# A change to a kernel

A Trainium2 kernel in raw Bass. Each change is traced through the code before it is run; then its result is given, and at the end why.

## The kernel

This version passes the check below. Parts that the changes do not touch are left out, as marked.

~~~python
# ... lines 1 to 10 stand in the diff
C = 128
T = 56
KEYS = 1500
H = 16
DH = C // H
PAIRS = H // 2
ROWS = 2 * T
KC = 125
KCH = KEYS // KC
SB = 3
SW = KEYS // SB
TB = KCH // SB
# ... lines 23 to 28 stand in the diff
ROPE = 32
RANK = 16
KD = RANK + ROPE
THETA = 100000.0
E = 8
I0 = 64
F1 = 512
FB = F1 // C
def chunks_of(tokens):
    w = 8 * T if tokens % (8 * T) == 0 else 2 * T
    return w, tokens // w
def phase_semaphores(nc, ctx, ph):
    mine = []
    def sem(name):
        mine.append(nc.alloc_semaphore(ph + name))
        return mine[-1]
# ... lines 45 to 49 left out
def norm_phase(nc, res, src_gate, want_rms, ph):
    XT, XN, UPD = res["XT"], res["XN"], res["UPD"]
    tokens = res["tokens"]
    W, N = chunks_of(tokens)
    with ExitStack() as ctx:
        sem = phase_semaphores(nc, ctx, ph)
        sb = lambda n, s: ctx.enter_context(nc.sbuf_tensor(ph + n, s, F32))
# ... lines 57 to 76 left out
        def cols(n):
            return slice(n * W, n * W + W)
        @block.tensor
        def _(pe):
            for n in range(N):
# ... lines 82 to 85 left out
                pe.matmul(mean_ps[n % 2][:, 0:W], res["avg"][:, :], XT[:, cols(n)], start=True, stop=True).then_inc(mean_done, 1)
# ... lines 87 to 96 left out
        def _(act):
            for n in range(N):
                act.wait_ge(dev_ready, n + 1)
                if n >= 2:
                    act.wait_ge(ms_done if want_rms is not None else var_done, n - 1)
                act.activation(sq[:, n % 2, :], dev[:, n % 2, :], ACT.Square).then_inc(sq_ready, 1)
                act.wait_ge(var_done, n + 1)
                if n >= 2:
                    act.wait_ge(rrms_ready if want_rms is not None else rstd_ready, n - 1)
                act.activation(sd[:, n % 2, :], var_ps[n % 2][:, 0:W], ACT.Sqrt, bias=res["eps"][:, 0:1]).then_inc(sd_ready, 1)
                if want_rms is not None:
                    act.wait_ge(xn_ready, n + 1)
                    act.activation(sq[:, n % 2, :], XN[:, cols(n)], ACT.Square).then_inc(sq2_ready, 1)
                    act.wait_ge(ms_done, n + 1)
                    act.activation(sd[:, n % 2, :], ms_ps[n % 2][:, 0:W], ACT.Sqrt, bias=res["eps"][:, 0:1]).then_inc(sd2_ready, 1)
        @block.vector
        def _(dve):
            for n in range(N):
                if src_gate is not None:
                    dve.scalar_tensor_tensor(XT[:, cols(n)], UPD[:, cols(n)], src_gate, XT[:, cols(n)], ALU.mult, ALU.add).then_inc(x_ready, 1)
# ... lines 117 to 120 left out
                dve.tensor_tensor(dev[:, n % 2, :], XT[:, cols(n)], mean_ps[n % 2][:, 0:W], ALU.subtract).then_inc(dev_ready, 1)
# ... lines 122 to 124 left out
                dve.tensor_tensor(XN[:, cols(n)], dev[:, n % 2, :], sd[:, n % 2, :], ALU.mult).then_inc(xn_ready, 1)
                if want_rms is not None:
# ... lines 127 to 129 left out
                    dve.wait_ge(rrms_ready, n + 1)
                    dve.scalar_tensor_tensor(out[:, cols(n)], XN[:, cols(n)], w, sd[:, n % 2, :], ALU.mult, ALU.mult).then_inc(h_ready, 1)
def load_phase(nc, res, ins, ph):
    with ExitStack() as ctx:
        sem = phase_semaphores(nc, ctx, ph)
        loaded = sem("loaded")
# ... lines 136 to 154 stand in the diff
    tokens = res["tokens"]
    masked = mask is not None
    W, N = chunks_of(tokens)
    with ExitStack() as ctx:
# ... lines 159 to 165 stand in the diff
        wo = sb("wo", [C, C])
# ... lines 167 to 183 stand in the diff
        o_sel = sb("o_sel", [ROWS, PAIRS, 2 * DH])
        o_nrm = sb("o_nrm", [ROWS, PAIRS, 2 * DH])
        oT = sb("oT", [C, ROWS])
        score_ps = pb("score_ps", [C, SB, 512])
        pT_ps = pb("pT_ps", [C, SB, 512])
        pv_ps = pb("pv_ps", [C, 512])
        misc_ps = pb("misc_ps", [C, 512])
# ... lines 191 to 202 stand in the diff
        s_taken = sem("s_taken")
        live_ready = sem("live_ready")
        nb_ready = sem("nb_ready")
        p_ready = sem("p_ready")
        pT_done = sem("pT_done")
        pT_ready = sem("pT_ready")
# ... lines 209 to 217 left out
        out_taken = sem("out_taken")
        block = ctx.enter_context(nc.Block())
        def over_batches(eng, batch):
            pairs = B // 2
            def pair(i, first, last):
                batch(i, 0, first, False)
                batch(i, 1, False, last)
            pair(0, True, pairs == 1)
            if pairs > 2:
                with eng.Fori(1, pairs - 1) as i:
                    pair(i, False, False)
            if pairs > 1:
                pair(pairs - 1, False, True)
        def early(i):
            return isinstance(i, int) and i == 0
        @block.sync
# ... lines 234 to 276 stand in the diff
                if u < SB:
                    mm = pe.matmul(misc_ps[:, 0:SW], wk[:, :], ctxT[:, s, u * SW:(u + 1) * SW], start=True, stop=True)
                else:
                    for jj in range(VJ):
# ... lines 281 to 294 stand in the diff
                pe.wait_ge(p_ready, n + 1)
# ... lines 296 to 302 stand in the diff
                if t == 0 and not first:
                    pe.wait_ge(pv_taken, 2 * b)
                if t == 4:
                    pe.wait_ge(pv_taken, 2 * b + 1)
                for j in range(KCH):
                    g = j % 4
                    mm = pe.matmul(pv_ps[32 * g:32 * g + 32, (t % 4) * ROWS:(t % 4 + 1) * ROWS], vx[:, s, j, t, :], pT[:, t % 2, j * ROWS:(j + 1) * ROWS], start=(j < 4), stop=(j >= KCH - 4))
                mm.then_inc(pv_done, 1)
            def select(b):
                pe.wait_ge(pv_taken, 2 * b + 2)
                for t in range(PAIRS):
                    mm = pe.matmul(misc_ps[0:ROWS, t * 2 * DH:(t + 1) * 2 * DH], pv_sb[:, t // 4, (t % 4) * ROWS:(t % 4 + 1) * ROWS], res["groupsum"][:, :], start=True, stop=True)
                mm.then_inc(sel_done, 1)
            def turn(b):
                pe.wait_ge(onrm_ready, b + 1)
                pe.transpose(misc_ps[:, 0:ROWS], o_nrm[:, :, :].rearrange("r p d -> r (p d)"), res["ident"][0:ROWS, 0:ROWS]).then_inc(oT_done, 1)
            def project(b):
                pe.wait_ge(oT_ready, b + 1)
                pe.matmul(misc_ps[:, 0:T], wo[:, :], oT[:, 0:T], start=True, stop=False)
                pe.matmul(misc_ps[:, 0:T], wo[:, :], oT[:, T:ROWS], start=False, stop=True).then_inc(out_done, 1)
# ... lines 323 to 334 stand in the diff
                            pe.wait_ge(osel_ready, b)
# ... lines 336 to 341 stand in the diff
                        transposes(b - 1, t + PAIRS - 2, False)
                    if t >= 3:
                        values(b, s, t - 3, first)
                    elif not first:
                        values(b - 1, 1 - s, t + PAIRS - 3, False)
# ... lines 347 to 354 stand in the diff
                            turn(b - 1)
                        else:
                            project(b - 1)
# ... lines 358 to 371 stand in the diff
                transposes(b, t, False)
                values(b, 1, t - 1, False)
            values(b, 1, PAIRS - 1, False)
            pe.wait_ge(out_taken, b)
            select(b)
            turn(b)
            project(b)
        @block.scalar
        def _(act):
# ... lines 381 to 391 stand in the diff
                act.wait_ge(pT_done, n + 1)
# ... lines 393 to 408 stand in the diff
        @block.vector
        def _(dve):
            def take_scores(b, s, t, first):
                n = PAIRS * b + t
                col = slice(t % 4, t % 4 + 1)
                dve.wait_ge(s_done, n + 1)
                if not (first and t < 2):
                    dve.wait_ge(p_ready, n - 1)
                out3 = s_sb[:, t % 2, :].rearrange("r (k w) -> r k w", k=SB)
                if masked:
                    if t == 0:
                        dve.wait_ge(mask_ready, b + 1)
                    dve.memset(carrier[:, :], 0.0)
                    m3 = maskb[:, s, :].bitcast(F32).rearrange("r (k w) -> r k w", k=SB)
                    dve.tensor_tensor_reduce(out3, score_ps[0:ROWS, :, 0:SW], m3, 1.0, -3.0e38, ALU.add, ALU.max, mx[:, col]).then_inc(s_taken, 1)
                    dve.wait_ge(s_taken, n + 1)
                    dve.tensor_scalar(live[:, col], mx[:, col], MASKED / 2, None, ALU.is_gt).then_inc(live_ready, 1)
                    dve.wait_ge(live_ready, n + 1)
                    dve.scalar_tensor_tensor(nb[:, col], mx[:, col], -1.0, live[:, col], ALU.mult, ALU.mult).then_inc(nb_ready, 1)
                else:
                    dve.tensor_scalar(out3, score_ps[0:ROWS, :, 0:SW], 1.0, None, ALU.mult, ALU.max, accum_out=mx[:, col]).then_inc(s_taken, 1)
                    dve.wait_ge(s_taken, n + 1)
                    dve.tensor_scalar(nb[:, col], mx[:, col], -1.0, None, ALU.mult).then_inc(nb_ready, 1)
# ... lines 432 to 438 stand in the diff
                    for jj in range(VJ):
                        ins = dve.tensor_tensor(vx[:, s, j + jj, :, 0:2 * DH], misc_ps[0:KC, jj * C:(jj + 1) * C].rearrange("k (p d) -> k p d", d=2 * DH), vb, ALU.add)
                    ins.then_inc(kv_ready, 1)
            def take_pv(b, half):
                dve.wait_ge(pv_done, PAIRS * b + 4 * half + 4)
                dve.tensor_copy(pv_sb[:, half, :], pv_ps[:, 0:4 * ROWS]).then_inc(pv_taken, 1)
            def normalise(b, s):
# ... lines 446 to 448 left out
                own = res["rowsel"][0:ROWS, :].unsqueeze(1).to_broadcast([ROWS, PAIRS, 2 * DH])
                dve.tensor_tensor(o_sel[:, :, :], misc_ps[0:ROWS, 0:C].rearrange("r (p d) -> r p d", d=2 * DH), own, ALU.mult).then_inc(osel_ready, 1)
                dve.wait_ge(recip_ready, b + 1)
                dve.wait_ge(osel_ready, b + 1)
                dve.tensor_tensor(o_nrm[:, :, :], o_sel[:, :, :], rrow[:, :].unsqueeze(2).to_broadcast([ROWS, PAIRS, 2 * DH]), ALU.mult).then_inc(onrm_ready, 1)
            def take_turned(b):
                dve.wait_ge(oT_done, b + 1)
                dve.tensor_copy(oT[:, :], misc_ps[:, 0:ROWS]).then_inc(oT_ready, 1)
            def take_out(b):
                dve.wait_ge(out_done, b + 1)
                dve.tensor_scalar(UPD[:, bass.ds(b * T, T)], misc_ps[:, 0:T], bias[:, 2:3], None, ALU.add).then_inc(out_taken, 1)
            def batch(i, s, first, last):
                b = 2 * i + s
                for t in range(PAIRS):
                    take_scores(b, s, t, first)
                    if not last and t < 2 * SB:
                        take_kv(b + 1, 1 - s, t)
                    if not first:
                        if t == 2:
                            take_pv(b - 1, 1)
                        elif t == 3:
                            normalise(b - 1, 1 - s)
                        elif t == 4:
                            take_turned(b - 1)
                        elif t == 5:
                            take_out(b - 1)
                    if t == 6:
                        take_pv(b, 0)
# ... lines 477 to 483 stand in the diff
            over_batches(dve, batch)
            take_pv(B - 1, 1)
            normalise(B - 1, 1)
            take_turned(B - 1)
            take_out(B - 1)
def rms_phase(nc, res, src, dst, w, ph):
    W, N = chunks_of(res["tokens"])
    with ExitStack() as ctx:
        sem = phase_semaphores(nc, ctx, ph)
        sq = ctx.enter_context(nc.sbuf_tensor(ph + "sq", [C, N, W], F32))
        sd = ctx.enter_context(nc.sbuf_tensor(ph + "sd", [C, N, W], F32))
        ms_ps = ctx.enter_context(nc.psum_tensor(ph + "ms", [C, N, 512], F32))
# ... lines 496 to 500 left out
        block = ctx.enter_context(nc.Block())
        @block.tensor
        def _(pe):
            for n in range(N):
# ... lines 505 to 507 left out
        def _(act):
            for n in range(N):
                act.activation(sq[:, n, :], src[:, n * W:(n + 1) * W], ACT.Square).then_inc(sq_ready, 1)
            for n in range(N):
                act.wait_ge(ms_done, n + 1)
                act.activation(sd[:, n, :], ms_ps[:, n, 0:W], ACT.Sqrt, bias=res["eps"][:, 0:1]).then_inc(sd_ready, 1)
        @block.vector
        def _(dve):
            for n in range(N):
# ... lines 517 to 519 left out
                dve.scalar_tensor_tensor(dst[:, n * W:(n + 1) * W], src[:, n * W:(n + 1) * W], w, sd[:, n, :], ALU.mult, ALU.mult).then_inc(dst_ready, 1)
class Steps:
    def __init__(self, eng, sem):
        self.eng, self.sem, self.n = eng, sem, 0
    def __call__(self, ins):
        self.n += 1
        ins.then_inc(self.sem, 1)
# ... lines 527 to 536 left out
def moe_phase(nc, res, w, ph):
    HN, UPD = res["HN"], res["UPD"]
    tokens = res["tokens"]
    NT = tokens // ROWS
    W, N = chunks_of(tokens)
    G = E // 2 + 1
    units = [(n, q) for n in range(N) for q in range(G)]
    with ExitStack() as ctx:
        sem = phase_semaphores(nc, ctx, ph)
        sb = lambda n, s, d=F32: ctx.enter_context(nc.sbuf_tensor(ph + n, s, d))
        pb = lambda n, s: ctx.enter_context(nc.psum_tensor(ph + n, s, F32))
# ... lines 548 to 588 left out
        def _(sp):
            for dst, src in weights:
                sp.dma_start(dst[tuple(slice(None) for _ in dst.shape)], src).then_inc(w_dma, 16)
        @block.tensor
        def _(pe):
            pe.wait_ge(w_dma, NW)
            for t in range(NT):
                mm = pe.matmul(r_ps[0:ROWS, t * E:(t + 1) * E], HN[:, t * ROWS:(t + 1) * ROWS], wgate[:, :], start=True, stop=True)
            mm.then_inc(logits_done, 1)
# ... lines 598 to 604 left out
            for k, (n, q) in enumerate(units):
# ... lines 606 to 613 left out
                for tt in range(W // ROWS):
# ... lines 615 to 618 left out
                    mm = pe.transpose(c_ps[0:m, k % 2, tt * ROWS:(tt + 1) * ROWS], wide, res["ident"][0:ROWS, 0:ROWS])
                mm.then_inc(c_done, 1)
# ... lines 621 to 624 left out
        def _(pool):
            pool.wait_ge(comb_ready, 1)
            for t in range(NT):
                pool.tensor_copy(comb_wide[:, t, :].rearrange("r (e i) -> r e i", i=I0), comb[:, t, :].unsqueeze(2).to_broadcast([ROWS, E + 1, I0])).then_inc(wide_ready, 1)
        @block.scalar
        def _(act):
            act.wait_ge(max_off, 1)
            act.activation(probs[:, :, :], probs[:, :, :], ACT.Exp).then_inc(exp_ready, 1)
# ... lines 633 to 639 left out
        def _(dve):
# ... lines 641 to 646 left out
            dve.tensor_tensor(probs[:, :, :], probs[:, :, :], each(stat[:, :]), ALU.subtract).then_inc(max_off, 1)
# ... lines 648 to 657 left out
            dve.tensor_tensor(comb[:, :, 0:E], probs[:, :, :], each(stat[:, :]), ALU.mult).then_inc(comb_ready, 1)
            def take(n):
                dve.wait_ge(y_done, (n + 1) * G)
                cols = slice(n * W, (n + 1) * W)
                dve.tensor_tensor(UPD[:, cols], UPD[:, cols], y_ps[:, 0:W], ALU.add).then_inc(y_taken, 1)
            for k, (n, q) in enumerate(units):
# ... lines 664 to 667 left out
                dve.tensor_tensor(hid[0:m, k % 2, :], sg[0:m, k % 2, :], u_ps[0:m, k % 2, 0:W], ALU.mult).then_inc(hu_ready, 1)
                dve.wait_ge(hu_ready, k + 1)
                dve.wait_ge(c_done, k + 1)
                dve.tensor_tensor(hid[0:m, k % 2, :], hid[0:m, k % 2, :], c_ps[0:m, k % 2, 0:W], ALU.mult).then_inc(hid_ready, 1)
# ... lines 672 to 674 left out
def expert_ffn_phase(nc, res, w, ph):
    XN, UPD = res["XN"], res["UPD"]
    tokens, B = res["tokens"], res["B"]
    W, N = chunks_of(tokens)
    BW = W // T
    with ExitStack() as ctx:
        sem = phase_semaphores(nc, ctx, ph)
        sb = lambda n, s, d=F32: ctx.enter_context(nc.sbuf_tensor(ph + n, s, d))
        pb = lambda n, s: ctx.enter_context(nc.psum_tensor(ph + n, s, F32))
# ... lines 684 to 701 left out
        part = sb("part", [C, 2, W])
# ... lines 703 to 723 left out
        def _(sp):
            for dst, src in small + [(w1, w["w1"]), (w2, w["w2"])]:
                sp.dma_start(dst[tuple(slice(None) for _ in dst.shape)], src).then_inc(w_dma, 16)
# ... lines 727 to 732 left out
        def _(pe):
# ... lines 734 to 744 left out
            def down(n, e, first):
# ... lines 746 to 748 left out
                for f in range(FB):
                    mm = pe.matmul(y_ps[:, e % 2, 0:W], w2[:, e, f, :], hs[:, e % 2, f, :], start=(f == 0), stop=(f == FB - 1))
# ... lines 751 to 774 left out
        def _(dve):
# ... lines 776 to 791 left out
            dve.tensor_tensor(diag[:, :, :], comb[:, :].unsqueeze(2).to_broadcast([B, E, B]), res["ident"][0:B, 0:B].unsqueeze(1).to_broadcast([B, E, B]), ALU.mult).then_inc(diag_ready, 1)
# ... lines 793 to 795 left out
            def chunk(n, first):
                cols = bass.ds(n * W, W)
# ... lines 798 to 812 left out
def store_phase(nc, res, gate, out, ph):
    XT, UPD = res["XT"], res["UPD"]
    W, N = chunks_of(res["tokens"])
    with ExitStack() as ctx:
        sem = phase_semaphores(nc, ctx, ph)
# ... lines 818 to 821 left out
        def _(dve):
            for n in range(N):
                cols = slice(n * W, (n + 1) * W)
# ... lines 825 to 831 left out
def self_attention_phase(nc, res, w, ph):
    XN, HN, UPD = res["XN"], res["HN"], res["UPD"]
    NT = res["B"] // 2
    Q = 2 * NOPE + 2 * ROPE
    with ExitStack() as ctx:
        sem = phase_semaphores(nc, ctx, ph)
        sb = lambda n, s, d=F32: ctx.enter_context(nc.sbuf_tensor(ph + n, s, d))
        pb = lambda n, s: ctx.enter_context(nc.psum_tensor(ph + n, s, F32))
# ... lines 840 to 857 left out
        s_sb = sb("s_sb", [C, 2, HF * T])
# ... lines 859 to 875 left out
        q_ready = sem("q_ready")
# ... lines 877 to 879 left out
        s_done = sem("s_done")
# ... lines 881 to 887 left out
        pT_done = sem("pT_done")
# ... lines 889 to 892 left out
        out_taken = sem("out_taken")
# ... lines 894 to 912 left out
        def _(pool):
# ... lines 914 to 916 left out
            def tile(i, s):
# ... lines 918 to 921 left out
                for twice in range(2):
                    ins = pool.tensor_copy(hs2[:, s, :, twice, :], src)
                ins.then_inc(hs_ready, 1)
                pool.wait_ge(rot_k, 2 * n + 2)
                if not first(i):
                    pool.wait_ge(s_done, n - 1)
                for b in range(2):
                    for hh in range(2):
                        half = slice(64 * hh, 64 * hh + 64)
                        pool.tensor_tensor(kblk[half, s, b, hh * T:hh * T + T], tck[half, b * T:b * T + T], tsk[half, b * T:b * T + T], ALU.add).then_inc(k_ready, 1)
                pool.wait_ge(k_ready, 4 * n + 4)
                for half in range(2):
                    pool.wait_ge(rot_b, 2 * n + half + 1)
                    g = 4 * (1 - half)
                    pool.tensor_tensor(qp[:, s, g:g + 4, 0:ROWS], tc_[:, half, :, :], ts_[:, half, :, :], ALU.add).then_inc(q_ready, 1)
            over_tiles(pool, tile)
        @block.tensor
        def _(pe):
# ... lines 940 to 942 left out
            for p in range(PAIRS):
                g = 32 * (p % 4)
                mm = pe.matmul(u_ps[g:g + 32, (p // 4) * C:(p // 4 + 1) * C], wkvb[:, p, :], wo[:, p, :], start=True, stop=True)
            mm.then_inc(fold_done, 1)
            pe.wait_ge(folded, 2)
            def turn(i, s):
                n = 2 * i + s
                pe.wait_ge(p_ready, n + 1)
                for p in range(PAIRS):
                    mm = pe.transpose(proj_ps[0:ROWS, p // 4, (p % 4) * C:(p % 4 + 1) * C], s_sb[:, s, p * ROWS:(p + 1) * ROWS], res["ident"][:, :])
                mm.then_inc(pT_done, 1)
            def project(i, s, turned):
                n = 2 * i + s
                tokens = HN[:, bass.ds(n * ROWS, ROWS)]
                for half in range(2):
# ... lines 958 to 962 left out
                    for k, wt in enumerate((wcos, wsin)):
                        for pp in range(4):
                            mm = pe.matmul(proj_ps[:, bank + k, pp * ROWS:(pp + 1) * ROWS], wt[:, 4 * (1 - half) + pp, :], tokens, start=True, stop=True)
                    mm.then_inc(proj_done, 1)
                    if half == 0:
# ... lines 968 to 972 left out
                        for b in range(2):
                            mm = pe.matmul(key_ps[0:ROWS, 256 + b * 2 * RANK:256 + (b + 1) * 2 * RANK], hs2[:, s, b, :, :].rearrange("c a t -> c (a t)"), wlat[:, :], start=True, stop=True)
                        mm.then_inc(key_done, 1)
            def scores(i, s):
                n = 2 * i + s
                pe.wait_ge(q_ready, 2 * n + 2)
                pe.wait_ge(k_ready, 4 * n + 4)
                if not (first(i) and s == 0):
                    pe.wait_ge(s_taken, n)
                for p in range(PAIRS):
                    for b in range(2):
                        mm = pe.matmul(s_ps[64 * b:64 * b + 64, p // 4, (p % 4) * ROWS:(p % 4 + 1) * ROWS], qp[:, s, p, b * T:b * T + 64], kblk[:, s, b, :], start=True, stop=True)
                mm.then_inc(s_done, 1)
            def finish(i, s, lat):
                n = 2 * i + s
                pe.wait_ge(pT_ready, n + 1)
                if not (first(i) and s == 0):
                    pe.wait_ge(out_taken, n)
                for pg in range(2):
                    for b in range(2):
                        for g in range(4):
                            p = 4 * pg + g
                            mm = pe.matmul(u_ps[32 * g:32 * g + 32, pg * ROWS + b * T:pg * ROWS + b * T + T], latb[:, s, b, :], pT[:, s, p * C + 64 * b:p * C + 64 * b + T], start=True, stop=True)
                mm.then_inc(u_done, 1)
                pe.wait_ge(u_ready, n + 1)
                for pg in range(2):
                    mm = pe.matmul(u_ps[:, 256:256 + ROWS], wout[:, pg, :], uT[:, s, pg * ROWS:(pg + 1) * ROWS], start=(pg == 0), stop=(pg == 1))
                mm.then_inc(out_done, 1)
# ... lines 1001 to 1018 left out
        def _(act):
            def exps(i, s):
                n = 2 * i + s
                act.wait_ge(sub_ready, n + 1)
                act.activation(s_sb[:, s, :], s_sb[:, s, :], ACT.Exp, scale=float(NOPE + ROPE) ** -0.5).then_inc(e_ready, 1)
            def take_turned(i, s):
                n = 2 * i + s
                act.wait_ge(pT_done, n + 1)
                if not first(i):
                    act.wait_ge(u_done, n - 1)
                act.activation(pT[:, s, :].rearrange("r (k w) -> r k w", k=2), proj_ps[0:ROWS, 0:2, :], ACT.Copy).then_inc(pT_ready, 1)
            def take_u(i, s):
# ... lines 1031 to 1034 left out
                act.activation(uT[:, s, :], u_ps[:, 0:2 * ROWS], ACT.Copy).then_inc(u_ready, 1)
# ... lines 1036 to 1052 left out
        def _(dve):
# ... lines 1054 to 1059 left out
            def rotate(i, s, half):
                n = 2 * i + s
                dve.wait_ge(proj_done, 2 * n + half + 1)
                if not (first(i) and s == 0):
                    dve.wait_ge(q_ready, 2 * n - 1 + half)
                for k, (dst, done) in enumerate(((tc_, rot_a), (ts_, rot_b))):
                    src = proj_ps[:, 2 * (1 - half) + k, 0:4 * ROWS].rearrange("c (m t) -> c m t", t=T)
                    dve.tensor_tensor(dst[:, half, :, :].rearrange("c p (b t) -> c (p b) t", t=T), src, table(k, 8), ALU.mult).then_inc(done, 1)
            def keys(i, s):
# ... lines 1069 to 1072 left out
                for k, dst in enumerate((tck, tsk)):
                    src = key_ps[:, k * ROWS:(k + 1) * ROWS].rearrange("c (b t) -> c b t", t=T)
                    dve.tensor_tensor(dst[:, :].rearrange("c (b t) -> c b t", t=T), src, table(k, 2), ALU.mult).then_inc(rot_k, 1)
                if not first(i):
                    dve.wait_ge(u_done, n - 1)
                for b in range(2):
                    dve.tensor_tensor(latb[:, s, b, :], key_ps[0:ROWS, 256 + b * 2 * RANK:256 + (b + 1) * 2 * RANK], latsel[:, :], ALU.mult).then_inc(lat_ready, 1)
            def softmax_front(i, s):
                n = 2 * i + s
                s3 = s_sb[:, s, :].rearrange("q (h t) -> q h t", t=T)
                dve.wait_ge(s_done, n + 1)
                if not first(i):
                    dve.wait_ge(pT_done, n - 1)
                dve.tensor_tensor(s_sb[:, s, :].rearrange("q (k h t) -> q k h t", k=2, t=T), s_ps[:, :, 0:4 * ROWS].rearrange("q k (h t) -> q k h t", t=T),
                                  causal[:, :].unsqueeze(1).unsqueeze(1).to_broadcast([C, 2, 8, T]), ALU.add).then_inc(s_taken, 1)
# ... lines 1088 to 1090 left out
                dve.tensor_tensor(s3, s3, mx[:, s, :].unsqueeze(2).to_broadcast([C, HF, T]), ALU.subtract).then_inc(sub_ready, 1)
            def softmax_back(i, s):
# ... lines 1093 to 1095 left out
                dve.tensor_reduce(rs[:, s, :], s3, AX.X, ALU.add).then_inc(sum_ready, 1)
# ... lines 1097 to 1099 left out
                dve.tensor_tensor(s3, s3, rs[:, s, :].unsqueeze(2).to_broadcast([C, HF, T]), ALU.mult).then_inc(p_ready, 1)
            def take_out(i, s):
                n = 2 * i + s
                dve.wait_ge(out_done, n + 1)
                cols = bass.ds(n * ROWS, ROWS)
                dve.tensor_tensor(UPD[:, cols], u_ps[:, 256:256 + ROWS], XN[:, cols], ALU.add).then_inc(out_taken, 1)
# ... lines 1106 to 1123 left out
def constants_self_attention():
# ... lines 1125 to 1135 left out
    for base in (0, 64):
        causal[base:base + T] = np.where(np.tril(np.ones((T, T), bool)), 0.0, -1.0e30)
    r = np.arange(ROWS)
    latsel = (r[:, None] // T == np.arange(2 * RANK)[None, :] // RANK).astype(f32)
    return {"tabs": tabs, "causal": causal, "latsel": latsel}
def lay_out_self_attention(Wq, Wkva, Wkvb, Wo):
    D = NOPE + ROPE
    q = Wq.reshape(C, PAIRS, 2, D)
    swap = np.arange(ROPE) ^ 1
    z = lambda *s: np.zeros(s, np.float32)
# ... lines 1146 to 1150 left out
    wqn = q[..., :NOPE].transpose(2, 3, 1, 0).reshape(2 * NOPE, PAIRS, C)
    kvb = Wkvb.reshape(RANK, PAIRS, 2, NOPE)
    wkvb = z(2, NOPE, PAIRS, 2, RANK)
    for h in range(2):
        wkvb[h, :, :, h, :] = kvb[:, :, h, :].transpose(2, 1, 0)
    wo = Wo.reshape(PAIRS, 2, D, C)[:, :, :NOPE].transpose(1, 2, 0, 3).reshape(2 * NOPE, PAIRS, C)
    lat = Wkva[:, :RANK]
    c = np.ascontiguousarray
    return {"wcos": c(wcos.reshape(C, PAIRS + 1, C)), "wsin": c(wsin.reshape(C, PAIRS + 1, C)), "wqn": c(wqn), "wkvb": c(wkvb.reshape(2 * NOPE, PAIRS, 2 * RANK)),
# ... lines 1160 to 1170 stand in the diff
    up = lambda a, s: np.ascontiguousarray(np.concatenate([pair(a), np.concatenate([s[0], z], 1)[:, None]], 1))
    down = np.concatenate([Wd.reshape(E // 2, C, C).transpose(1, 0, 2), np.concatenate([sWd[0], z.T], 0)[:, None]], 1)
    return {"wg": up(Wg, sWg), "wu": up(Wu, sWu), "wd": np.ascontiguousarray(down)}
def build_program(nc, aps, out, B):
    tokens = B * T
    with ExitStack() as ctx:
# ... lines 1177 to 1184 stand in the diff
        xattn_phase(nc, res, {k: aps[k + "_0"] for k in ("qwT", "kwT", "vwT", "owT", "bias", "vb")} | {"ctxT": aps["ctxT"]}, aps["mask"], "p2_")
        norm_phase(nc, res, gate(0), (res["rmsw"][:, 0:1], res["HN"]), "p3_")
        self_attention_phase(nc, res, aps, "p4_")
        rms_phase(nc, res, res["UPD"], res["HN"], res["rmsw"][:, 1:2], "p5_")
        moe_phase(nc, res, aps, "p6_")
        norm_phase(nc, res, gate(2), None, "p7_")
        xattn_phase(nc, res, {k: aps[k + "_1"] for k in ("qwT", "kwT", "vwT", "owT", "bias", "vb")} | {"ctxT": aps["ctxT"]}, None, "p8_")
        norm_phase(nc, res, gate(1), None, "p9_")
        expert_ffn_phase(nc, res, aps, "p10_")
        store_phase(nc, res, gate(3), out, "p11_")
def lay_out(a):
    c = np.ascontiguousarray
    a = {k: np.asarray(v) for k, v in a.items()}
    B = a["x"].shape[0]
    o = {"xT": c(a["x"].reshape(B * T, C).T), "ctxT": c(a["ctx_1024"].transpose(0, 2, 1)), "mask": a["mask_BxSxS2_if1"]}
    o["gates"] = c(np.broadcast_to(np.concatenate([a["g_xattn"], a["g_ffn"]])[None, :], (C, 4)))
    for layer, names in ((0, ("qw", "kw", "vw", "ow", "qb", "kb", "vb", "ob")), (1, ("Wq", "Wk", "Wv", "Wo", "bq", "bk", "bv", "bo"))):
        qw, kw, vw, ow, qb, kb, vb, ob = (a[f"L{layer}_xattn_{n}"] for n in names)
        for n, m in (("qwT", qw), ("kwT", kw), ("vwT", vw), ("owT", ow)):
            o[f"{n}_{layer}"] = c(m.T)
        o[f"bias_{layer}"] = c(np.stack([qb, kb, ob], 1))
        o[f"vb_{layer}"] = c(np.broadcast_to(vb, (C, C)))
    f = lambda n: a["L0_ffn_" + n]
    o["rmsw"] = c(np.stack([f("w_ln1"), f("w_ln2")], 1))
    o |= lay_out_self_attention(f("Wq"), f("Wkva"), f("Wkvb"), f("Wo"))
    o |= lay_out_experts0(f("Wg"), f("Wu"), f("Wd"), f("sWg"), f("sWu"), f("sWd"))
    o["wgate"] = f("Wgate")
    o["ebias"] = c(np.broadcast_to(f("expert_bias"), (ROWS, E)))
    o["iota"] = c(np.broadcast_to(np.arange(E, dtype=np.float32), (ROWS, E)))
    f = lambda n: a["L1_ffn_" + n]
    o["wr"] = f("Wr")
    o["iota1"] = c(np.broadcast_to(np.arange(E, dtype=np.float32), (C, E)))
    o["w1"] = c(f("W1").transpose(1, 0, 2))
    o["w2"] = c(f("W2").reshape(E, FB, C, C).transpose(2, 0, 1, 3))
    o["b1"] = c(f("b1").reshape(E, FB, C).transpose(2, 0, 1))
    o["b2"] = c(f("b2").T)
    return o | constants_xattn() | constants_self_attention()
def kernel(**inputs):
    import concourse.bacc as bacc
    from concourse.bass_utils import run_bass_kernel_spmd
    arrays = lay_out(inputs)
    B = arrays["ctxT"].shape[0]
# ... lines 1227 to 1232 left out
~~~

## The check

Each version is built for the chip and then run in the instruction-level simulator with its race detector on. The run must end, and the outputs must be finite and agree with the reference within bounds. A version can fail by a data race, a semaphore race, a deadlock, NaN or inf, wrong values, a read of memory that it has not written, or a refusal by the build. The simulator fills memory that was never written with NaN and refuses most reads of bytes that still belong to an earlier tile. The race detector takes semaphore waits and drains, with what follows from them, as order. Queue order serves between TensorE's matmuls and transposes, except in the row-tile case below; on another engine it does not order a compute instruction's write after an earlier compute instruction's read, whatever the distance. It also counts as data races, when nothing orders them, two engines on one PSUM bank and 32-partition quadrant, reads included; two matmuls from different row tiles of one tiling mode into one bank and quadrant; and two Pool instructions in which different Q7 cores both read or both write the same 16 partitions, the cores being counted from each operand's start partition. A wait on an engine's compute instruction covers its earlier compute instructions. Most reads of SBUF or PSUM bytes last written under another tensor's name are refused, padding included.

## Change 1, to the kernel above

~~~diff
--- before.py
+++ after.py
@@ -1,10 +1,12 @@
 from contextlib import ExitStack
+import ml_dtypes
 import numpy as np
 import concourse.bass as bass
 from concourse import mybir
 F32 = mybir.dt.float32
 I32 = mybir.dt.int32
 U32 = mybir.dt.uint32
+BF16 = mybir.dt.bfloat16
 ALU = mybir.AluOpType
 ACT = mybir.ActivationFunctionType
 AX = mybir.AxisListType
@@ -23,6 +25,9 @@
 VB = 3
 VJ = KCH // VB
 MASKED = -1.0e9
+Q_PART = (0, 0, 1, 1, 0, 2)
+K_PART = (0, 1, 0, 1, 2, 0)
+SLOTS = len(Q_PART)
 EPS = 1e-5
 HF = 16
 NOPE = 32
@@ -136,19 +141,20 @@
         made = sem("made")
         block = ctx.enter_context(nc.Block())
         todo = [(res["XT"], ins["xT"]), (res["gates"], ins["gates"]), (res["ident"], ins["ident"]),
-                (res["headsel"], ins["headsel"]), (res["rowsel"], ins["rowsel"]), (res["groupsum"], ins["groupsum"]), (res["rmsw"], ins["rmsw"])]
+                (res["slothead"], ins["slothead"]), (res["rowsel"], ins["rowsel"]), (res["groupsum"], ins["groupsum"]), (res["rmsw"], ins["rmsw"])]
         @block.sync
         def _(sp):
             for dst, src in todo:
                 sp.dma_start(dst[:, :], src).then_inc(loaded, 16)
-            sp.wait_ge(loaded, 16 * len(todo))
+            sp.dma_start(res["qsel"][:, :, :, :], ins["qsel"]).then_inc(loaded, 16)
+            sp.wait_ge(loaded, 16 * (len(todo) + 1))
         @block.vector
         def _(dve):
             dve.memset(res["avg"][:, :], 1.0 / C).then_inc(made, 1)
             dve.memset(res["eps"][:, :], EPS).then_inc(made, 1)
         @block.scalar
         def _(act):
-            act.wait_ge(loaded, 16 * len(todo))
+            act.wait_ge(loaded, 16 * (len(todo) + 1))
             act.activation(res["gates"][:, :], res["gates"][:, :], ACT.Tanh).then_inc(made, 1)
 def xattn_phase(nc, res, w, mask, ph):
     XN, UPD, B = res["XN"], res["UPD"], res["B"]
@@ -159,7 +165,8 @@
         sem = phase_semaphores(nc, ctx, ph)
         sb = lambda n, s, d=F32: ctx.enter_context(nc.sbuf_tensor(ph + n, s, d))
         pb = lambda n, s: ctx.enter_context(nc.psum_tensor(ph + n, s, F32))
-        qT = sb("qT", [C, tokens])
+        q32 = sb("q32", [C, tokens])
+        qpart = sb("qpart", [C, 3, tokens], BF16)
         wq = sb("wq", [C, C])
         wk = sb("wk", [C, C])
         wv = sb("wv", [C, C])
@@ -167,17 +174,20 @@
         bias = sb("bias", [C, 3])
         vbias = sb("vbias", [C, C])
         ctxT = sb("ctxT", [C, 2, KEYS])
-        kT = sb("kT", [C, 2, KEYS])
-        qblk = sb("qblk", [C, 2, H, T])
+        kpart = sb("kpart", [C, 3, KEYS], BF16)
+        krest = sb("krest", [C, 2, SW])
+        kpack = sb("kpack", [SLOTS * 2 * DH, 2, PAIRS, KEYS], BF16)
+        qpack = sb("qpack", [SLOTS * 2 * DH, 2, PAIRS, 2, T], BF16)
         vx = sb("vx", [KC, 2, KCH, PAIRS, 32])
         maskb = sb("maskb", [ROWS, 2, KEYS], I32 if masked else F32) if masked else None
         s_sb = sb("s_sb", [ROWS, 2, KEYS])
-        p_sb = sb("p_sb", [ROWS, 4, KEYS])
+        p_sb = sb("p_sb", [ROWS, 2, KEYS])
         pT = sb("pT", [KC, 2, KCH * ROWS])
         mx = sb("mx", [ROWS, 4])
         live = sb("live", [ROWS, 4])
         nb = sb("nb", [ROWS, 4])
         carrier = sb("carrier", [ROWS, 1])
+        pool_carrier = sb("pool_carrier", [C, 1])
         rowsum = sb("rowsum", [ROWS, 2, PAIRS])
         rrow = sb("rrow", [ROWS, PAIRS])
         pv_sb = sb("pv_sb", [C, 2, 4 * ROWS])
@@ -191,12 +201,20 @@
         w_dma = sem("w_dma")
         vx_zero = sem("vx_zero")
         q_done = sem("q_done")
-        qT_ready = sem("qT_ready")
+        q32_ready = sem("q32_ready")
+        q0_ready = sem("q0_ready")
+        qrest_ready = sem("qrest_ready")
+        q1_ready = sem("q1_ready")
+        q2_ready = sem("q2_ready")
         ctx_dma = [sem("ctx_dma0"), sem("ctx_dma1")]
         mask_dma = [sem("mask_dma0"), sem("mask_dma1")]
         mask_ready = sem("mask_ready")
-        q_ready = sem("q_ready")
-        ctx_read = sem("ctx_read")
+        qpack_done = sem("qpack_done")
+        qpack_ready = sem("qpack_ready")
+        k0_ready = sem("k0_ready")
+        k1_ready = sem("k1_ready")
+        k2_ready = sem("k2_ready")
+        kpack_dma = [sem("kpack_dma0"), sem("kpack_dma1")]
         kv_done = sem("kv_done")
         kv_ready = sem("kv_ready")
         s_done = sem("s_done")
@@ -234,43 +252,68 @@
         def _(sp):
             for dst, src in ((wq, w["qwT"]), (wk, w["kwT"]), (wv, w["vwT"]), (wo, w["owT"]), (bias, w["bias"]), (vbias, w["vb"])):
                 sp.dma_start(dst[:, :], src).then_inc(w_dma, 16)
-            def load(i, s):
+            def load_context(i, s):
                 b = 2 * i + s
                 if not early(i):
                     sp.wait_ge(kv_done, 6 * (b - 1))
                 sp.dma_start(ctxT[:, s, :], w["ctxT"][bass.ds(b, 1), :, :].rearrange("a c k -> (a c) k")).then_inc(ctx_dma[s], 16)
+            def load_mask(i, s):
+                b = 2 * i + s
                 if masked:
                     if not early(i):
                         sp.wait_ge(s_taken, PAIRS * (b - 1))
                     for half in range(2):
                         sp.dma_start(maskb[half * T:half * T + T, s, :], mask[bass.ds(b, 1), :, :].rearrange("a q k -> (a q) k")).then_inc(mask_dma[s], 16)
-            load(0, 0)
-            load(0, 1)
+            def pack_keys(i, s):
+                b = 2 * i + s
+                sp.wait_ge(k0_ready, SB * b + SB)
+                sp.wait_ge(k2_ready, SB * b + SB)
+                if not early(i):
+                    sp.wait_ge(s_done, PAIRS * (b - 1))
+                for slot, part in enumerate(K_PART):
+                    sp.dma_start(kpack[slot * 2 * DH:(slot + 1) * 2 * DH, s, :, :].rearrange("x p k -> p x k"),
+                                 kpart[:, part, :].rearrange("(p x) k -> p x k", x=2 * DH)).then_inc(kpack_dma[s], 16)
+            for s in range(2):
+                load_context(0, s)
+                load_mask(0, s)
+            pack_keys(0, 0)
+            def ahead(i):
+                load_context(i + 1, 0)
+                pack_keys(i, 1)
+                load_mask(i + 1, 0)
+                load_context(i + 1, 1)
+                pack_keys(i + 1, 0)
+                load_mask(i + 1, 1)
             if B > 2:
-                with sp.Fori(1, B // 2) as i:
-                    load(i, 0)
-                    load(i, 1)
+                ahead(0)
+            if B > 4:
+                with sp.Fori(1, B // 2 - 1) as i:
+                    ahead(i)
+            pack_keys(B // 2 - 1, 1)
         @block.gpsimd
         def _(pool):
             pool.memset(vx[:, :, :, :, 2 * DH:32], 0.0).then_inc(vx_zero, 1)
-            def prepare(i, s):
-                b = 2 * i + s
-                if early(i):
-                    pool.wait_ge(qT_ready, N)
-                else:
-                    pool.wait_ge(s_done, PAIRS * (b - 1))
+            def split_keys(b):
+                for u in range(SB):
+                    cols = slice(u * SW, (u + 1) * SW)
+                    pool.wait_ge(kv_ready, 6 * b + u + 1)
+                    pool.tensor_copy(kpart[:, 1, cols], krest[:, u % 2, :]).then_inc(k1_ready, 1)
+                    pool.wait_ge(k1_ready, SB * b + u + 1)
+                    pool.tensor_tensor(kpart[:, 2, cols], krest[:, u % 2, :], kpart[:, 1, cols], ALU.subtract).then_inc(k2_ready, 1)
+            def make_mask(i, s):
                 if masked:
                     pool.wait_ge(mask_dma[s], 32 * (i + 1))
-                q_b = qT[:, bass.ds(b * T, T)].unsqueeze(1).to_broadcast([C, H, T])
-                pool.tensor_tensor(qblk[:, s, :, :], q_b, res["headsel"][:, :].unsqueeze(2).to_broadcast([C, H, T]), ALU.mult).then_inc(q_ready, 1)
-                if masked:
+                    pool.tensor_copy(pool_carrier[:, :], res["eps"][:, :])
                     pool.tensor_scalar(maskb[:, s, :].bitcast(F32), maskb[:, s, :], 0.0, MASKED, ALU.is_equal, ALU.mult).then_inc(mask_ready, 1)
-            prepare(0, 0)
-            prepare(0, 1)
-            if B > 2:
-                with pool.Fori(1, B // 2) as i:
-                    prepare(i, 0)
-                    prepare(i, 1)
+            def batch(i, s, first, last):
+                if not last:
+                    split_keys(2 * i + s + 1)
+                if not first and not (early(i) and s == 1):
+                    make_mask(i, s)
+            split_keys(0)
+            make_mask(0, 0)
+            make_mask(0, 1)
+            over_batches(pool, batch)
         @block.tensor
         def _(pe):
             def kv_unit(b, s, u):
@@ -281,14 +324,20 @@
                         j = (u - SB) * VJ + jj
                         mm = pe.matmul(misc_ps[0:KC, jj * C:(jj + 1) * C], ctxT[:, s, j * KC:(j + 1) * KC], wv[:, :], start=True, stop=True)
                 mm.then_inc(kv_done, 1)
-            def scores(b, s, t, first):
+            def place_queries(b):
+                for p in range(PAIRS):
+                    for part in range(3):
+                        mm = pe.matmul(misc_ps[0:SLOTS * 2 * DH, p * T:(p + 1) * T], res["qsel"][:, part, p, :], qpart[:, part, bass.ds(b * T, T)], start=(part == 0), stop=(part == 2))
+                mm.then_inc(qpack_done, 1)
+            def scores(i, s, t, first):
+                b = 2 * i + s
                 if t == 0:
-                    pe.wait_ge(q_ready, b + 1)
-                    pe.wait_ge(kv_ready, 6 * b + 6)
+                    pe.wait_ge(qpack_ready, 2 * b + 2)
+                    pe.wait_ge(kpack_dma[s], 16 * SLOTS * (i + 1))
                 if not (first and t == 0):
                     pe.wait_ge(s_taken, PAIRS * b + t)
                 for k in range(SB):
-                    mm = pe.matmul(score_ps[0:ROWS, k, 0:SW], qblk[:, s, 2 * t:2 * t + 2, :].rearrange("c h q -> c (h q)"), kT[:, s, k * SW:(k + 1) * SW], start=True, stop=True)
+                    mm = pe.matmul(score_ps[0:ROWS, k, 0:SW], qpack[:, s, t, :, :].rearrange("x h q -> x (h q)"), kpack[:, s, t, k * SW:(k + 1) * SW], start=True, stop=True)
                 mm.then_inc(s_done, 1)
             def transposes(b, t, first):
                 n = PAIRS * b + t
@@ -296,7 +345,7 @@
                 if not (first and t == 0):
                     pe.wait_ge(pT_ready, n)
                 for j in range(KCH):
-                    mm = pe.transpose(pT_ps[0:KC, j // TB, (j % TB) * ROWS:(j % TB + 1) * ROWS], p_sb[:, t % 4, j * KC:(j + 1) * KC], res["ident"][0:ROWS, 0:ROWS])
+                    mm = pe.transpose(pT_ps[0:KC, j // TB, (j % TB) * ROWS:(j % TB + 1) * ROWS], p_sb[:, t % 2, j * KC:(j + 1) * KC], res["ident"][0:ROWS, 0:ROWS])
                 mm.then_inc(pT_done, 1)
             def values(b, s, t, first):
                 pe.wait_ge(pT_ready, PAIRS * b + t + 1)
@@ -323,12 +372,11 @@
             def batch(i, s, first, last):
                 b = 2 * i + s
                 for t in range(PAIRS):
-                    scores(b, s, t, first)
+                    scores(i, s, t, first)
                     if not last and t < 2 * SB:
                         if t == 0:
                             pe.wait_ge(ctx_dma[1 - s], 16 * (i + 1 + s))
-                            if not early(i):
-                                pe.wait_ge(out_taken, b - 1)
+                            pe.wait_ge(qpack_ready, 2 * b + 2)
                         else:
                             pe.wait_ge(kv_ready, 6 * b + 6 + t)
                         if not first and t == 4:
@@ -336,6 +384,11 @@
                         if not first and t == 5:
                             pe.wait_ge(oT_ready, b)
                         kv_unit(b + 1, 1 - s, t)
+                    if not last and t == 2 * SB:
+                        pe.wait_ge(kv_ready, 6 * b + 12)
+                        if not first:
+                            pe.wait_ge(out_taken, b)
+                        place_queries(b + 1)
                     if t >= 2:
                         transposes(b, t - 2, first)
                     elif not first:
@@ -347,8 +400,6 @@
                     if not first and 3 <= t <= 5:
                         if not last:
                             pe.wait_ge(kv_ready, 6 * b + 6 + t + 1)
-                        elif t == 3:
-                            pe.wait_ge(out_taken, b - 1)
                         if t == 3:
                             select(b - 1)
                         elif t == 4:
@@ -358,14 +409,17 @@
             pe.wait_ge(w_dma, 16 * 6)
             for n in range(N):
                 if n >= 1:
-                    pe.wait_ge(qT_ready, n)
+                    pe.wait_ge(q32_ready, n)
                 pe.matmul(misc_ps[:, 0:W], wq[:, :], XN[:, n * W:(n + 1) * W], start=True, stop=True).then_inc(q_done, 1)
-            pe.wait_ge(qT_ready, N)
+            pe.wait_ge(q32_ready, N)
             pe.wait_ge(ctx_dma[0], 16)
             for u in range(2 * SB):
                 if u:
                     pe.wait_ge(kv_ready, u)
                 kv_unit(0, 0, u)
+            pe.wait_ge(kv_ready, 2 * SB)
+            pe.wait_ge(q2_ready, N)
+            place_queries(0)
             over_batches(pe, batch)
             b = B - 1
             for t in (PAIRS - 2, PAIRS - 1):
@@ -381,11 +435,11 @@
             def exps(b, s, t, first):
                 n = PAIRS * b + t
                 act.wait_ge(nb_ready, n + 1)
-                if not (first and t < 4):
-                    act.wait_ge(pT_done, n - 3)
+                if not (first and t < 2):
+                    act.wait_ge(pT_done, n - 1)
                 if t == 0 and not early_b[0]:
                     act.wait_ge(osel_ready, b - 1)
-                act.activation(p_sb[:, t % 4, :], s_sb[:, t % 2, :], ACT.Exp, bias=nb[:, t % 4:t % 4 + 1],
+                act.activation(p_sb[:, t % 2, :], s_sb[:, t % 2, :], ACT.Exp, bias=nb[:, t % 4:t % 4 + 1],
                                scale=live[:, t % 4:t % 4 + 1] if masked else 1.0, accum_out=rowsum[:, s, t:t + 1]).then_inc(p_ready, 1)
             def evacuate(b, t, first):
                 n = PAIRS * b + t
@@ -393,16 +447,38 @@
                 if not (first and t < 2):
                     act.wait_ge(pv_done, n - 1)
                 act.activation(pT[:, t % 2, :].rearrange("p (k w) -> p k w", k=SB), pT_ps[0:KC, :, 0:TB * ROWS], ACT.Copy).then_inc(pT_ready, 1)
+            def first_part(b, u, packed):
+                act.wait_ge(kv_done, 6 * b + u + 1)
+                if u == 0 and packed is not None:
+                    act.wait_ge(kpack_dma[packed[0]], packed[1])
+                act.activation(kpart[:, 0, u * SW:(u + 1) * SW], misc_ps[:, 0:SW], ACT.Identity, bias=bias[:, 1:2]).then_inc(k0_ready, 1)
+            def take_queries(b, s):
+                act.wait_ge(qpack_done, b + 1)
+                for hh in range(2):
+                    act.activation(qpack[:, s, :, hh, :], misc_ps[0:SLOTS * 2 * DH, 0:PAIRS * T].rearrange("x (p q) -> x p q", q=T), ACT.Copy, scale=res["slothead"][:, hh:hh + 1]).then_inc(qpack_ready, 1)
             early_b = [False]
             def batch(i, s, first, last):
                 b = 2 * i + s
                 early_b[0] = early(i)
                 for t in range(PAIRS):
+                    if not last and t < SB:
+                        first_part(b + 1, t, (s, 16 * SLOTS * (i + 1)))
+                    if not last and t == 2 * SB:
+                        take_queries(b + 1, 1 - s)
                     if t >= 2:
                         evacuate(b, t - 2, first)
                     elif not first:
                         evacuate(b - 1, t + PAIRS - 2, False)
                     exps(b, s, t, first)
+            for n in range(N):
+                cols = slice(n * W, (n + 1) * W)
+                act.wait_ge(q32_ready, n + 1)
+                act.activation(qpart[:, 0, cols], q32[:, cols], ACT.Copy).then_inc(q0_ready, 1)
+                act.wait_ge(qrest_ready, n + 1)
+                act.activation(qpart[:, 1, cols], q32[:, cols], ACT.Copy).then_inc(q1_ready, 1)
+            for u in range(SB):
+                first_part(0, u, None)
+            take_queries(0, 0)
             over_batches(act, batch)
             for t in (PAIRS - 2, PAIRS - 1):
                 evacuate(B - 1, t, False)
@@ -432,7 +508,10 @@
             def take_kv(b, s, u):
                 dve.wait_ge(kv_done, 6 * b + u + 1)
                 if u < SB:
-                    dve.tensor_scalar(kT[:, s, u * SW:(u + 1) * SW], misc_ps[:, 0:SW], bias[:, 1:2], None, ALU.add).then_inc(kv_ready, 1)
+                    dve.wait_ge(k0_ready, SB * b + u + 1)
+                    if u == 2 or not (isinstance(b, int) and b == 0):
+                        dve.wait_ge(k2_ready, SB * b + u - 1)
+                    dve.scalar_tensor_tensor(krest[:, u % 2, :], misc_ps[:, 0:SW], bias[:, 1:2], kpart[:, 0, u * SW:(u + 1) * SW], ALU.add, ALU.subtract).then_inc(kv_ready, 1)
                 else:
                     j = (u - SB) * VJ
                     vb = vbias[0:KC, :].rearrange("k (p d) -> k p d", d=2 * DH)
@@ -477,7 +556,13 @@
             dve.wait_ge(w_dma, 16 * 6)
             for n in range(N):
                 dve.wait_ge(q_done, n + 1)
-                dve.tensor_scalar(qT[:, n * W:(n + 1) * W], misc_ps[:, 0:W], bias[:, 0:1], float(DH) ** -0.5, ALU.add, ALU.mult).then_inc(qT_ready, 1)
+                cols = slice(n * W, (n + 1) * W)
+                dve.tensor_scalar(q32[:, cols], misc_ps[:, 0:W], bias[:, 0:1], float(DH) ** -0.5, ALU.add, ALU.mult).then_inc(q32_ready, 1)
+                dve.wait_ge(q0_ready, n + 1)
+                dve.tensor_tensor(q32[:, cols], q32[:, cols], qpart[:, 0, cols], ALU.subtract).then_inc(qrest_ready, 1)
+                dve.wait_ge(qrest_ready, n + 1)
+                dve.wait_ge(q1_ready, n + 1)
+                dve.tensor_tensor(qpart[:, 2, cols], q32[:, cols], qpart[:, 1, cols], ALU.subtract).then_inc(q2_ready, 1)
             dve.wait_ge(vx_zero, 1)
             for u in range(2 * SB):
                 take_kv(0, 0, u)
@@ -1160,11 +1245,15 @@
             "wo0": c(wo), "wlat": c(np.concatenate([lat, lat], 1))}
 def constants_xattn():
     c = np.arange(C)
-    headsel = (c[:, None] // DH == np.arange(H)[None, :]).astype(np.float32)
     d = np.arange(2 * DH)
     rowsel = ((c[:, None] // T == d[None, :] // DH) & (c[:, None] < ROWS)).astype(np.float32)
     groupsum = (c[:, None] % 32 == d[None, :]).astype(np.float32)
-    return {"ident": np.eye(C, dtype=np.float32), "headsel": headsel, "rowsel": rowsel, "groupsum": groupsum}
+    x = np.arange(SLOTS * 2 * DH)
+    part = np.array(Q_PART)[x // (2 * DH)]
+    qsel = (part[None, None, None, :] == np.arange(3)[None, :, None, None]) & (
+        c[:, None, None, None] == np.arange(PAIRS)[None, None, :, None] * 2 * DH + (x % (2 * DH))[None, None, None, :])
+    slothead = (x[:, None] // DH % 2 == np.arange(2)[None, :]).astype(np.float32)
+    return {"ident": np.eye(C, dtype=np.float32), "rowsel": rowsel, "groupsum": groupsum, "slothead": slothead, "qsel": qsel.astype(ml_dtypes.bfloat16)}
 def lay_out_experts0(Wg, Wu, Wd, sWg, sWu, sWd):
     z = np.zeros((C, I0), np.float32)
     pair = lambda a: a.reshape(E // 2, 2, C, I0).transpose(2, 0, 1, 3).reshape(C, E // 2, C)
@@ -1177,8 +1266,9 @@
         sb = lambda n, s: ctx.enter_context(nc.sbuf_tensor(n, s, F32))
         res = {"B": B, "tokens": tokens}
         for name, shape in (("XT", [C, tokens]), ("XN", [C, tokens]), ("UPD", [C, tokens]), ("HN", [C, tokens]), ("gates", [C, 4]), ("avg", [C, C]), ("eps", [C, 1]),
-                            ("ident", [C, C]), ("headsel", [C, H]), ("rowsel", [C, 2 * DH]), ("groupsum", [C, 2 * DH]), ("rmsw", [C, 2])):
+                            ("ident", [C, C]), ("slothead", [SLOTS * 2 * DH, 2]), ("rowsel", [C, 2 * DH]), ("groupsum", [C, 2 * DH]), ("rmsw", [C, 2])):
             res[name] = sb(name, shape)
+        res["qsel"] = ctx.enter_context(nc.sbuf_tensor("qsel", [C, 3, PAIRS, SLOTS * 2 * DH], BF16))
         gate = lambda k: res["gates"][:, k:k + 1]
         load_phase(nc, res, aps, "p0_")
         norm_phase(nc, res, None, None, "p1_")
~~~

### Trace

1. The diff in order.
 - Head: `BF16`, `Q_PART`, `K_PART`, `SLOTS = 6` added.
 - `load_phase`: `headsel` becomes `slothead`, `qsel` loaded, waits go to `len(todo) + 1`.
 - Buffers: `qT`, `kT`, `qblk` go; `q32`, `qpart`, `kpart`, `krest`, `kpack`, `qpack`, `pool_carrier` come; `p_sb` goes from 4 slots to 2.
 - Semaphores: `qT_ready`, `q_ready`, `ctx_read` go; `q32/q0/qrest/q1/q2_ready`, `qpack_done`, `qpack_ready`, `k0/k1/k2_ready`, `kpack_dma[2]` come.
 - sync: loads split, `pack_keys` added. gpsimd: `prepare` becomes `split_keys` and `make_mask`.
 - tensor: `place_queries`; scores read `qpack` and `kpack`; `out_taken` waits move.
 - scalar: `first_part`, `take_queries`, query parts. vector: `krest`, query remainders.
 - Constants and `res` follow.

2. Load counts. `todo` has 7 entries and `qsel` makes 8 DMAs, so 16 * 8 = 128 = `16 * (len(todo) + 1)`. `slothead` is [96, 2] on both sides and `qsel` is [128, 3, 8, 96] bf16 on both sides. Closed.

3. Query split. For chunk n: DVE writes `q32` (`q32_ready` n+1), Act writes part 0 (`q0_ready`), DVE subtracts in place after `q0_ready`, Act writes part 1 after `qrest_ready`, DVE writes part 2 after `qrest_ready` and `q1_ready`. The in-place write is ordered after Act's read. PE reuses `misc_ps` at n ≥ 1 after `q32_ready` n, the bank's only read. `place_queries(0)` waits `q2_ready, N`, which covers all three parts. Closed by that wait.

4. `misc_ps` turnover. In batch b, t=0, `kv_unit(b+1)` follows `pe.wait_ge(qpack_ready, 2 * b + 2)`, so both Act reads of the placed queries are complete. At t=6, `place_queries(b+1)` waits `kv_ready, 6 * b + 12` = all 6(b+2) units, and `out_taken, b`, reached when `take_out(b-1)` runs in DVE's t=5. Do the removed `out_taken` waits leave a hole? `place_queries(b)` has already waited `out_taken, b - 1` one batch earlier, and `select(b-1)` comes later on PE. Act's `first_part` and DVE's `take_kv` both read the bank, but DVE waits `k0_ready, SB * b + u + 1` first. No overlap.

5. `krest` slots. Uses alternate 0, 1, 0 within a batch and start at 0 again. At (b, u=0), slot 0 was last read for (b-1, u=2), which is `k2_ready` = 3b, while DVE waits only 3b - 1. Is there a hole? The same step waits `k0_ready` 3b+1. Act's `first_part(b, 0, ...)` has waited for `kpack_dma` of batch b-1, and `pack_keys` for b-1 waited `k2_ready, SB * b + SB` with its own index, which is 3b. Transitively closed. At u=1 the need is 3b-1 and the wait 3b; at u=2 the need is 3b+1 and the wait 3b+1.

6. `kpart` and `kpack`. Part 0 is overwritten only after `kpack_dma` of the previous batch is full: 6 DMAs, 96 each round, `16 * SLOTS * (i + 1)`. Parts 1 and 2 follow `kv_ready`, which follows `k0_ready`. `kpack[s]` is rewritten after `s_done, PAIRS * (b - 1)`, that is, after batch b-2's scores. These counts hold.

7. `p_sb` with 2 slots: `exps` waits `pT_done, n - 1`, which means transposes n-2 finished; the same slot was used by n-2. `take_queries(b+1)` writes `qpack[1-s]` after `qpack_done`, which follows batch b-1's scores on PE. Closed.

8. The key DMA's pattern: `kpart[:, part, :].rearrange("(p x) k -> p x k", x=2 * DH)` puts a partition step of one row in dim 1, and the destination puts partitions in dim 1 behind the free dim p. The Trainium skill's DMA page says a non-leading dim that steps whole partitions mis-addresses on the chip, while the plain transposed form is rejected by neuron-cc. Whether this check's builder or simulator applies that is not shown; it remains a possible refusal or wrong value, not a certain one.

9. Pool order against DVE order. The old `prepare` waited only for scores and the mask DMA. The new body is:
 `if not last: split_keys(2 * i + s + 1)` and then
 `if not first and not (early(i) and s == 1): make_mask(i, s)`.
 Prelude: `split_keys(0)`, `make_mask(0, 0)`, `make_mask(0, 1)`, so `mask_ready` = 2.
 Batch 0: `split_keys(1)`, no mask. Batch 1 (i=0, s=1): `split_keys(2)`, no mask.
 Batch 2 (i=1, s=0): `split_keys(3)` first, then `make_mask(1, 0)`, the mask of batch 2 itself.

10. Can `split_keys(3)` finish before that mask? Its first line is `pool.wait_ge(kv_ready, 6 * b + u + 1)` with b=3, u=0: value 19. Units of batches 0 to 2 give 18. The 19th comes from `take_kv(3, 1, 0)`, which DVE issues as `take_kv(b + 1, 1 - s, t)` in batch 2 at t=0, after `take_scores(2, 0, 0, ...)`.
 `take_scores` at t == 0 has `dve.wait_ge(mask_ready, b + 1)`: value 3. `mask_ready` stands at 2, and its third increment is the `tensor_scalar` in `make_mask(1, 0)`, behind `split_keys(3)` in Pool's queue.
 So Pool waits for DVE's 19th `kv_ready`, and DVE waits for Pool's third `mask_ready`. Neither wait has another incrementer.

11. When does this apply? `mask` is given in phase `p2_`, so `masked` is true. Batch 2 must exist and not be the last: B ≥ 4. If B is 2 the cycle is absent. B is not printed, but `if B > 4: with sp.Fori(...)`, `pairs > 2` and the `8 * T` chunk width indicate larger B. In the unmasked phase `p8_` there is no such wait.

12. Is the sync queue able to break it? `load_mask(1, 0)` needs `s_taken` 8, already reached after batch 0, so the mask data does arrive; only Pool's order holds it back. The other engines drain behind: PE stops once `s_taken` for batch 2 does not move.

13. Forecast. The cycle of step 10 holds on every schedule in the first attention phase, ahead of any value comparison. The DMA pattern of step 8 is the remaining rival, and SBUF space cannot be formed without B. The expected first failure is a hang in batch 2 of the masked phase.

Verdict before the run: it deadlocks (chance of passing: 4 in 100).

### Result

The version was refused by the build.

~~~text
AssertionError: Cannot rearrange SBTensorHandle or PSumTensorHandle across different partitions
  line 1275, in build_program: xattn_phase(nc, res, {k: aps[k + "_0"] for k in ("qwT", "kwT", "vwT", "owT", "bias", "vb")} | {"ctxT": aps["ctxT"]}, aps["mask"], "p2_")
  line 251, in xattn_phase: @block.sync
  line 279, in _: pack_keys(0, 0)
  line 274, in pack_keys: sp.dma_start(kpack[slot * 2 * DH:(slot + 1) * 2 * DH, s, :, :].rearrange("x p k -> p x k"),
~~~

## Trying a fix

Step 8 named it as a possible refusal: line 274's `rearrange("x p k -> p x k")` moves `kpack`'s partition dim off dim 0, and the paired `kpart` view splits it. Each 16-partition block needs its own copy. Steps 9 and 10's mask deadlock waits behind it and needs reordering.

~~~diff
--- before.py
+++ after.py
@@ -272,6 +272,7 @@
                     sp.wait_ge(s_done, PAIRS * (b - 1))
                 for slot, part in enumerate(K_PART):
-                    sp.dma_start(kpack[slot * 2 * DH:(slot + 1) * 2 * DH, s, :, :].rearrange("x p k -> p x k"),
-                                 kpart[:, part, :].rearrange("(p x) k -> p x k", x=2 * DH)).then_inc(kpack_dma[s], 16)
+                    for p in range(PAIRS):
+                        sp.dma_start(kpack[slot * 2 * DH:(slot + 1) * 2 * DH, s, p, :],
+                                     kpart[p * 2 * DH:(p + 1) * 2 * DH, part, :]).then_inc(kpack_dma[s], 16)
             for s in range(2):
                 load_context(0, s)
@@ -307,8 +308,8 @@
                     pool.tensor_scalar(maskb[:, s, :].bitcast(F32), maskb[:, s, :], 0.0, MASKED, ALU.is_equal, ALU.mult).then_inc(mask_ready, 1)
             def batch(i, s, first, last):
+                if not first and not (early(i) and s == 1):
+                    make_mask(i, s)
                 if not last:
                     split_keys(2 * i + s + 1)
-                if not first and not (early(i) and s == 1):
-                    make_mask(i, s)
             split_keys(0)
             make_mask(0, 0)
@@ -334,5 +335,5 @@
                 if t == 0:
                     pe.wait_ge(qpack_ready, 2 * b + 2)
-                    pe.wait_ge(kpack_dma[s], 16 * SLOTS * (i + 1))
+                    pe.wait_ge(kpack_dma[s], 16 * SLOTS * PAIRS * (i + 1))
                 if not (first and t == 0):
                     pe.wait_ge(s_taken, PAIRS * b + t)
@@ -463,5 +464,5 @@
                 for t in range(PAIRS):
                     if not last and t < SB:
-                        first_part(b + 1, t, (s, 16 * SLOTS * (i + 1)))
+                        first_part(b + 1, t, (s, 16 * SLOTS * PAIRS * (i + 1)))
                     if not last and t == 2 * SB:
                         take_queries(b + 1, 1 - s)
~~~

Both sides of each copy are now plain [16, 1500] slices with partitions in dim 0. A round has 48 copies, so 768 increments, and both waits use that product. The mask of batch 2 now precedes `split_keys(3)`, and its load needs only `s_taken` 8, so the cycle opens. Remaining risks are a limit on semaphore values or outstanding DMAs, and a build refusal further down, such as the per-partition `scale` on `ACT.Copy`. A pass is likelier than not. Chance of passing: 72 in 100.

The patched version failed with a data race.

~~~text
RaceCondition: Single-core race (core 0)
WRITE(p2_pool_carrier) without proper synchronization with prior op WRITE(p2_pool_carrier) which is Pool instruction #13, but this WRITE is only synchronized with Pool instructions through #11.
Prior Instruction I-600 :  PL TensorCopy wait:S[p2_mask_dma0]>=32 out=[dt.float32@p2_pool_carrier_set:[[1, 128], [1, 1]]] in=[dt.float32@eps_set:[[1, 128], [1, 1]]] 
Current Instruction I-603 :  PL TensorCopy wait:S[p2_mask_dma1]>=32 out=[dt.float32@p2_pool_carrier_set:[[1, 128], [1, 1]]] in=[dt.float32@eps_set:[[1, 128], [1, 1]]] 
~~~

### A second try, on top of the first

The run shows the refusal is gone, and that the first patch left a race that the refusal had hidden. In Pool's prelude `make_mask(0, 0)` and `make_mask(0, 1)` each copy `eps` into the one `pool_carrier`. The message's prior write is I-600, Pool instruction #13, and the current one is I-603; its wait on `p2_mask_dma1` >= 32 concerns a DMA only, so Pool is known complete through #11. Nothing waits for the first copy or for the `tensor_scalar` after it, and the detector does not take Pool's queue as order between the two writes. Change 1 brought in this carrier. A repair has to make each mask wait for the previous one: `mask_ready` at b counts the earlier `tensor_scalar`, and such a wait covers the copy before it. DVE's `carrier` is already ordered by its `s_taken` wait.

~~~diff
--- before.py
+++ after.py
@@ -304,4 +304,6 @@
             def make_mask(i, s):
                 if masked:
+                    if not (early(i) and s == 0):
+                        pool.wait_ge(mask_ready, 2 * i + s)
                     pool.wait_ge(mask_dma[s], 32 * (i + 1))
                     pool.tensor_copy(pool_carrier[:, :], res["eps"][:, :])
~~~

Before the mask of batch b, Pool waits for `mask_ready` b, which its own earlier `tensor_scalar` instructions supply, so no new cycle arises; each copy is then ordered after the previous one, in the loop too. The `krest`, `kpart` and `qpack` rewrites trace back to waits. What remains is the unrun part: the batches, where the reordered masks and the 768-increment rounds first act, and the value comparison. Chance of passing: 80 in 100.

The patched version passed the check.

The pass confirms legal copies, matching `kpack_dma` counts and ordered carrier writes; the masks' reorder was never run alone, nor the patched version on a chip. The patch cures the refusal. Every line that names `pool_carrier` stands in the diffs: none reads it, and each copy writes the same `eps`, so the second try's wait changes no value and only meets the check. "A repair has to make each mask wait for the previous one" is too strict: only the prelude's pair lacked order, since each later mask follows a `k1_ready` wait of `split_keys` that covers the mask before it. "Nothing waits for the first copy or for the `tensor_scalar` after it" is too wide: DVE has `dve.wait_ge(mask_ready, b + 1)`; Pool had no such wait. Given up: one copy per slot becomes eight, and splitting the next keys comes after the mask.

## Why change 1 failed

An SBUF or PSUM handle may not be rearranged across partitions: the rule comes from the message, and the build applies it while it traces the copy. Before the change `kT` was written by DVE and read in place by PE, so no copy moved keys between partitions. No run shows the source's split of the 128 partitions alone.

The second fault's rule, shown by the first try's run: two writes of one location by Pool need a wait or a drain, or what follows from one, to order them for the check; Pool's queue did not order these two. The old `prepare` wrote no carrier, so the prelude's two masks, each in its own half of `maskb`, had nothing in common to write.

On a chip. The build refuses this version, so no program exists and nothing reaches a chip.

The trace in hindsight. Step 8 quoted the source's expression, described the destination's in words and gave the skill's warning, then left it as "a possible refusal or wrong value, not a certain one". The partition dim's move is visible in `"x p k -> p x k"`; a build that let it through would still have mis-addressed on the chip, since the DGE takes the partition from dim 0 only. Step 13 then ranked a hang above it, though a refusal comes before every run.

The cycle of steps 9 to 11 holds on the printed lines for B of 4 or more, but was not run: the patched version puts `make_mask` before `split_keys`. Step 9's "waited only for scores and the mask DMA" leaves out the old `prepare`'s `qT_ready` wait for the first pair; the cycle does not turn on it.

The trace missed the carrier. Step 1 lists `pool_carrier` among the new buffers, and step 9 lists the prelude's two masks, yet no step asks what orders the second write of that buffer after the first.

To carry over. When a change rearranges an SBUF or PSUM operand, in a DMA or elsewhere, check first that its partition dim stays whole and in dim 0; a build refusal there precedes any deadlock found further on. Then look for the wait or drain that orders successive writes of every new scratch buffer, even on one engine other than TensorE; it may stand elsewhere and order them through other waits.
